# A change to a kernel

A Trainium2 kernel in raw Bass. Each change is traced through the code before it is run; then its result is given, and at the end why.

## The inputs

From the reference program:

~~~python
kernel_name = 'mk_gnn_preln_d1_gnn_r8_a14c38'
_drawn_inputs = setup_inputs
def setup_inputs(seed: int=0):
    np.random.seed(seed)
    _w = jnp.asarray
    def _rec_inputs():
        import jax
        import jax.numpy as jnp
        _gk = jax.random.key(seed)
        x = -0.000202 + 1 * jax.random.normal(jax.random.fold_in(_gk, 1), (6250, 128), jnp.float32)
        _s = jax.random.randint(jax.random.fold_in(_gk, 2), (50000,), 0, 6250, jnp.int32)
        _d = jax.random.randint(jax.random.fold_in(_gk, 3), (50000,), 0, 6250, jnp.int32)
        _loop = jnp.arange(6250, dtype=jnp.int32)
        src = jnp.concatenate([_s, _d, _loop])
        dst = jnp.concatenate([_d, _s, _loop])
        _o = jnp.argsort(dst, stable=True)
        src = src[_o]
        dst = dst[_o]
        edge_attr_128 = -8.16379e-05 + 0.999858 * jax.random.normal(jax.random.fold_in(_gk, 12), (106250, 128), jnp.float32)
        return (x, src, dst, edge_attr_128)
    x, src, dst, edge_attr_128 = _rec_inputs()
    def _L0_gnn_setup():
        import jax, jax.numpy as jnp
        import numpy as np
        N_NODES = 6250
        N_EDGES = 100000
        F_X = 128
        F_E = 128
        HIDDEN = 512
        F_OUT = 128
        key = jax.random.key(seed)
        k1, k2, k3, k4, k5, k6 = jax.random.split(key, 6)
        nodes = jax.random.normal(k1, (N_NODES, F_X), dtype=jnp.float32)
        edge_attr = jax.random.normal(k2, (N_EDGES, F_E), dtype=jnp.float32)
        senders = jax.random.randint(k3, (N_EDGES,), 0, N_NODES, dtype=jnp.int32)
        receivers = jax.random.randint(k4, (N_EDGES,), 0, N_NODES, dtype=jnp.int32)
        W1 = jax.random.normal(k5, (F_E + F_X, HIDDEN), dtype=jnp.float32) * (1.0 / np.sqrt(F_E + F_X))
        b1 = jnp.zeros((HIDDEN,), dtype=jnp.float32)
        W2 = jax.random.normal(k6, (HIDDEN, F_OUT), dtype=jnp.float32) * (1.0 / np.sqrt(HIDDEN))
        b2 = jnp.zeros((F_OUT,), dtype=jnp.float32)
        return {'nodes': nodes, 'edge_attr': edge_attr, 'senders': senders, 'receivers': receivers, 'W1': W1, 'b1': b1, 'W2': W2, 'b2': b2}
    _L0_gnn_all = _L0_gnn_setup()
    _L0_gnn_in = {k: v for k, v in _L0_gnn_all.items() if k in ('W1', 'b1', 'W2', 'b2')}
    del _L0_gnn_all
    return {'x': x, 'src': src, 'dst': dst, 'edge_attr_128': edge_attr_128, 'L0_gnn_W1': _L0_gnn_in['W1'], 'L0_gnn_b1': _L0_gnn_in['b1'], 'L0_gnn_W2': _L0_gnn_in['W2'], 'L0_gnn_b2': _L0_gnn_in['b2']}
def setup_inputs(seed=0):
    import zlib
    import numpy as np
    out = dict(_drawn_inputs(seed))
    spreads = {'L0_gnn_b1': (0.0, 0.1), 'L0_gnn_b2': (0.0, 0.1)}
    factors = {}
    for name, (base, spread) in spreads.items():
        noise = np.random.default_rng([zlib.crc32(name.encode()), seed]).standard_normal(out[name].shape)
        drawn = base * np.exp(spread * noise) if base else spread * noise
        out[name] = jnp.asarray(drawn.astype(out[name].dtype))
    for name, factor in factors.items():
        out[name] = (out[name] * factor).astype(out[name].dtype)
    return out
~~~

## The kernel

This version passes the check below. Parts that the changes do not touch are left out, as marked.

~~~python
from contextlib import ExitStack
import concourse.bass as bass
from concourse import mybir
P = 128
F32 = mybir.dt.float32
F32R = mybir.dt.float32r
I32 = mybir.dt.int32
ALU = mybir.AluOpType
ACT = mybir.ActivationFunctionType
AX_X = mybir.AxisListType.X
G = 3
CHUNK = P * G
W = 32
TILES = 4
ROUND = TILES * CHUNK
RING = 8
HOTS = 8
BLOCK = 2 * P
SLACK = 3 * CHUNK
WIDE = 512
CLEARS = 8
def graph_layer(nc, x, dst, edge_attr, W1, b1, W2, b2, out):
    N, F = x.shape
    E = edge_attr.shape[0]
    H = W1.shape[1]
    HT = H // P
    MEAN = E // N
    FULL = E // CHUNK
    REST = E - FULL * CHUNK
    GR = 7
    KREST = REST // GR
    NR = FULL // TILES
    NROUNDS = NR + 1
    NB = -(-N // BLOCK)
    NLAST = N - (NB - 1) * BLOCK
    NWIDE = -(-(N + W) // WIDE)
    CC = FULL - 2 * P
# ... lines 38 to 40 left out
    def rounds_by(b):
        if b >= NB - 1:
            return NROUNDS
        need = MEAN * BLOCK * (b + 1) + SLACK
        return min(-(-need // ROUND), NR)
    for b in range(NB - 1):
        assert ROUND * rounds_by(b) - SLACK >= MEAN * BLOCK * (b + 1) or rounds_by(b) == NROUNDS
    ROUNDS = [list(range(rounds_by(b - 1) if b else 0, rounds_by(b))) for b in range(NB)]
    assert max(len(r) for r in ROUNDS) <= 4
    def chunks_of(r):
        return [FULL] if r == NR else list(range(r * TILES, (r + 1) * TILES))
    def chunks_by(b):
        return min(rounds_by(b) * TILES, FULL) + (rounds_by(b) == NROUNDS)
    def width(b):
        return NLAST // 2 if isinstance(b, int) and b == NB - 1 else P
    ONES = 3
    NS = (NB + ONES) // 2
    assert (NB - ONES) % 2 == 0
    def blocks_of(s):
        if isinstance(s, int) and s < ONES:
            return [s]
        return [s * 2 - ONES, s * 2 - ONES + 1]
    def start_of(s):
        return s * BLOCK if isinstance(s, int) and s < ONES else s * (2 * BLOCK) - ONES * BLOCK
    def group_of(b):
        return b if b < ONES else (b + ONES) // 2
    def group1(k):
        b = k - 1
        return group_of(b) if b >= 0 and blocks_of(group_of(b))[-1] == b else None
    def group2(k):
        return group1(k - 1)
    EARLY = ONES
    FLAG = 19
    assert group1(FLAG) is not None and group2(FLAG) is None
    def cols_of(s):
        return sum(2 * width(b) for b in blocks_of(s))
    def place(b):
        first = BLOCK if b >= ONES and (b - ONES) % 2 else 0
        return slice(first, first + 2 * width(b))
    with ExitStack() as ctx:
        def sb(name, shape, dt=F32):
            return ctx.enter_context(nc.sbuf_tensor(name, shape, dt))
        def sem(name):
            return ctx.enter_context(nc.semaphore(name))
# ... lines 85 to 88 left out
        xs = sb("xs", [P, NB, 2 * F])
        onehot = sb("onehot", [P, HOTS, TILES * G, W])
        relA = sb("relA", [P, CHUNK])
        relB = sb("relB", [P, CHUNK])
# ... lines 93 to 97 left out
        colB = sb("colB", [P, 8])
# ... lines 99 to 105 left out
        ident = sb("ident", [P, P])
        sums = sb("sums", [P, 2, 4 * F])
        w1 = sb("w1", [P, 2, H])
        w1_hi = sb("w1_hi", [P, 2, H], F32R)
        w1_lo = sb("w1_lo", [P, 2, H], F32R)
# ... lines 111 to 124 left out
        hidden = sb("hidden", [P, HT, 2 * BLOCK])
        outrow = sb("outrow", [P, 2, 2 * F])
        early = hidden[:, :, :].rearrange("p t n -> p (t n)").bitcast(I32)
        dstA = early[:, 0:CHUNK]
        dstB = early[:, CHUNK:2 * CHUNK]
# ... lines 130 to 136 left out
        bank = [ctx.enter_context(nc.psum_tensor(f"bank{i}", [P, 512], F32)) for i in range(8)]
        sums_ps = bank[0]
        turn_ps = bank[1]
        tr_ps = bank[2]
        hid_ps = [bank[3], bank[4], bank[6], bank[7]]
        out_ps = bank[5]
        row_ps = bank[5]
        last_ps = turn_ps
        misc_ps = bank[7]
        dst_landed = [sem(f"dst_landed{i}") for i in range(4)]
        x_first_landed = sem("x_first_landed")
        x_next_landed = sem("x_next_landed")
        x_landed = [sem(f"x_landed{i}") for i in range(4)]
        x_last_landed = sem("x_last_landed")
        b1_landed = sem("b1_landed")
        b2_landed = sem("b2_landed")
        w1_landed = sem("w1_landed")
        w2_landed = sem("w2_landed")
        edges_landed = [sem(f"edges_landed{i}") for i in range(RING)]
        const_step = sem("const_step")
        ident_ready = sem("ident_ready")
        limit_ready = sem("limit_ready")
        iota_i_ready = sem("iota_i_ready")
        iota_ready = sem("iota_ready")
        agg_cleared = sem("agg_cleared")
        rel_ready = sem("rel_ready")
        rel_turned = sem("rel_turned")
        rel_copied = sem("rel_copied")
        bases_turned = sem("bases_turned")
        bases_ready = sem("bases_ready")
# ... lines 167 to 182 left out
        w1_hi_ready = sem("w1_hi_ready")
        w1_ready = sem("w1_ready")
# ... lines 185 to 189 left out
        hidden_summed = sem("hidden_summed")
        hidden_ready = sem("hidden_ready")
# ... lines 192 to 210 left out
        x_v = x[0:(NB - 1) * BLOCK, :].rearrange("(b p j) f -> p b (j f)", p=P, j=2)
# ... lines 212 to 216 left out
        def _(sp):
            def load(r):
                if r >= RING:
                    sp.wait_ge(round_summed, r - RING + 1)
                slot = r % RING
                if r == NR:
                    sp.dma_start(edges[0:KREST, slot, 0:GR * F], rest_v).then_inc(edges_landed[slot], 16)
                else:
                    sp.dma_start(edges[:, slot, :].rearrange("p (t n) -> p t n", t=TILES),
                                 rounds_v[:, r, :, :]).then_inc(edges_landed[slot], 16)
            def load_x(b):
                if b - 3 >= 4:
                    sp.wait_ge(x_landed[b % 4], 16 * ((b - 3) // 4))
                sp.dma_start(xs[:, b, :], x_v[:, b, :]).then_inc(x_landed[b % 4], 16)
            def store(n, s):
                sp.wait_ge(out_added, n + 1)
                bs = blocks_of(s)
                if isinstance(s, int) and s == NS - 1:
                    sp.dma_start(out_v[:, bs[0], :], outrow[:, 0, :]).then_inc(stored, 16)
                    sp.wait_ge(last_added, 1 if n < NS else 2)
                    sp.dma_start(out_last_v, outrow[0:width(NB - 1), 1, :]).then_inc(stored, 16)
                elif len(bs) == 1:
                    sp.dma_start(out_v[:, s, :], outrow[:, s % 2, :]).then_inc(stored_one[s % 2] if n < NS else stored, 16)
                else:
                    sp.dma_start(out_v[:, bass.ds(bs[0], 2), :], outrow[:, :, :]).then_inc(stored, 16)
            sp.dma_start(dstA[:, :], dst[0:P * CHUNK].rearrange("(c e) -> c e", e=CHUNK)).then_inc(dst_landed[0], 16)
            load(0)
            load(1)
            sp.dma_start(w1[:, :, :], W1.rearrange("(t p) h -> p t h", p=P)).then_inc(w1_landed, 16)
            load(2)
            sp.dma_start(xs[:, 1:3, :], x_v[:, 1:3, :]).then_inc(x_next_landed, 16)
            load(3)
            load(4)
            sp.dma_start(w2[:, :, :], W2.rearrange("(t p) f -> p t f", p=P)).then_inc(w2_landed, 16)
            for r in range(5, RING):
                load(r)
            for k in range(NB):
                if 3 <= k + 3 < NB - 1:
                    load_x(k + 3)
                if k + 3 == NB - 1:
                    sp.dma_start(xs[0:NLAST // 2, NB - 1, :], x_last_v).then_inc(x_last_landed, 16)
                early = k <= EARLY + 1
                if early and group2(k - 1) is not None:
# ... lines 260 to 265 left out
            store(NS - 2, NS - 2)
            sp.wait_ge(flag_ready, 1)
            again = sp.value_load(flag[0:1, 0:1], min_val=0, max_val=1)
            store(NS - 1, NS - 1)
            sp.wait_ge(stored, 16 * (NS - ONES + 1))
            with sp.If(again > 0):
                with sp.Fori(0, FULL) as c:
                    sp.wait_ge(wide_summed, c * NWIDE + 1)
                    sp.dma_start(edges[:, 0:1, 0:G * F], chunks_v[:, bass.ds(c, 1), :]).then_inc(wide_landed, 16)
                sp.wait_ge(wide_summed, FULL * NWIDE + 1)
                sp.dma_start(edges[0:KREST, 0, 0:GR * F], rest_v).then_inc(wide_landed, 16)
# ... lines 277 to 283 left out
        def _(pool):
            def spread(b):
                w, par = width(b), b % 2
                pool.wait_ge(stats_ready, b + 1)
                if b >= 2:
                    pool.wait_ge(xn_ready, b - 1)
                nc.gpsimd.tensor_scalar(var[0:w, par, :], meanvar[0:w, par, :, 1], 1e-5, None,
                                        ALU.add).then_inc(var_ready, 1)
                nc.gpsimd.tensor_scalar(negmean[0:w, par, :], meanvar[0:w, par, :, 0], -1.0, None,
                                        ALU.mult).then_inc(var_ready, 1)
                pool.wait_ge(var_ready, 2 * b + 2)
                nc.gpsimd.tensor_tensor(rstd[0:w, par, :], var[0:w, par, :], power[0:w, :], ALU.pow).then_inc(pow_ready, 1)
                pool.wait_ge(pow_ready, b + 1)
                nc.gpsimd.tensor_tensor(shift[0:w, par, :], negmean[0:w, par, :], rstd[0:w, par, :],
                                        ALU.mult).then_inc(rstd_ready, 1)
            nc.gpsimd.memset(ident[:, :], 0.0).then_inc(const_step, 1)
            nc.gpsimd.iota(iota_i[:, 0:WIDE], [[1, WIDE]], base=0, channel_multiplier=0).then_inc(iota_i_ready, 1)
            for i in range(3):
                nc.gpsimd.iota(limit_i[:, i:i + 1], [[0, 1]], base=i * P * CHUNK - SLACK,
                               channel_multiplier=CHUNK).then_inc(const_step, 1)
            nc.gpsimd.memset(power[:, :], -0.5).then_inc(const_step, 1)
            pool.wait_ge(const_step, 5)
            nc.gpsimd.affine_select(out=ident[:, :], in_=ident[:, :], compare_op=ALU.not_equal, fill=1.0,
                                    base=0, pattern=[[-1, P]], channel_multiplier=1).then_inc(ident_ready, 1)
            nc.gpsimd.tensor_copy(limit[:, :], limit_i[:, :]).then_inc(limit_ready, 1)
            n = NWIDE * WIDE // CLEARS
            def clear(first, last):
                for i in range(first, last):
                    nc.gpsimd.memset(aggT[:, i * n:(i + 1) * n], 0.0).then_inc(agg_cleared, 1)
            clear(0, 1)
            pool.wait_ge(rel_ready, 1)
            clear(1, 6)
            pool.wait_ge(rel_ready, 4)
            spread(0)
            clear(6, CLEARS)
            for b in range(1, NB):
                spread(b)
        @block.scalar
        def _(act):
            act.dma_start(xs[:, 0, :], x_v[:, 0, :]).then_inc(x_first_landed, 16)
            act.dma_start(dstB[:, :], dst[P * CHUNK:2 * P * CHUNK].rearrange("(c e) -> c e", e=CHUNK)
                          ).then_inc(dst_landed[1], 16)
            act.dma_start(dstC[:, :], dst[2 * P * CHUNK:FULL * CHUNK].rearrange("(c e) -> c e", e=CHUNK)
                          ).then_inc(dst_landed[2], 16)
            act.dma_start(dstD[:, :], dst[FULL * CHUNK:E].rearrange("(a e) -> a e", a=1)).then_inc(dst_landed[3], 16)
            act.dma_start(b1_row[:, :], b1.rearrange("(t p) -> t p", p=P)).then_inc(b1_landed, 16)
            act.dma_start(b2_all[:, :], b2.partition_broadcast(P)).then_inc(b2_landed, 16)
            def normalise(b):
                w, par = width(b), b % 2
                act.wait_ge(rstd_ready, b + 1)
                if b >= 2:
                    act.wait_ge(h_turned, b - 1)
                for j in range(2):
                    ins = nc.scalar.activation(xn[0:w, par, j, :], xs[0:w, b, j * F:(j + 1) * F], ACT.Relu,
                                               bias=shift[0:w, par, j:j + 1], scale=rstd[0:w, par, j:j + 1])
                ins.then_inc(xn_ready, 1)
            def h_out(b):
                w = width(b)
                act.wait_ge(h_turned, b + 1)
                nc.scalar.activation(hT_hi[:, b * BLOCK:b * BLOCK + 2 * w], tr_ps[:, 0:2 * w],
                                     ACT.Copy).then_inc(hT_hi_ready, 1)
            def copy_sums(k):
                act.wait_ge(round_summed, rounds_by(k))
                if k >= 2:
                    act.wait_ge(sums_turned, k - 1)
                rows, n = (W, F) if k == NB - 1 else (P, len(ROUNDS[k]) * F)
                nc.scalar.activation(sums[0:rows, k % 2, 0:n], sums_ps[0:rows, 0:n], ACT.Copy).then_inc(sums_copied, 1)
            def round_agg(b, added, halves, n):
                act.wait_ge(agg_added, added)
                if not (isinstance(n, int) and n == 0):
                    act.wait_ge(hidden_summed, n * HT)
                nc.scalar.activation(agg_hi[:, halves].rearrange("f (j p) -> f j p", j=2),
                                     aggT[:, bass.ds(b * BLOCK, halves.stop - halves.start)
                                          ].rearrange("f (p j) -> f j p", j=2), ACT.Copy).then_inc(agg_hi_ready, 1)
            def relu(n, s):
                cols = cols_of(s)
                for t in range(HT):
                    act.wait_ge(hidden_summed, n * HT + t + 1)
                    if t == 0 and not (isinstance(n, int) and n == 0):
                        act.wait_ge(out_summed, n)
                    nc.scalar.activation(hidden[:, t, 0:cols], hid_ps[t][:, 0:cols], ACT.Relu,
                                         bias=b1_col[:, t:t + 1]).then_inc(hidden_ready, 1)
            act.wait_ge(iota_i_ready, 1)
            nc.scalar.activation(iota[:, :], iota_i[:, 0:WIDE], ACT.Copy).then_inc(iota_ready, 1)
            act.wait_ge(w1_landed, 16)
            nc.scalar.activation(w1_hi[:, :, :], w1[:, :, :], ACT.Copy).then_inc(w1_hi_ready, 1)
            normalise(0)
            act.wait_ge(rel_turned, 3)
            act.wait_ge(rel_copied, 5)
            nc.scalar.activation(b1_col[:, :], misc_ps[:, 96:96 + HT], ACT.Copy).then_inc(b1_ready, 1)
            h_out(0)
            copy_sums(0)
            act.wait_ge(b1_ready, 1)
            for k in range(1, NB):
                early = k <= EARLY
                if 2 <= k <= EARLY + 1:
                    h_out(k - 1)
                if k >= EARLY + 2:
                    h_out(k)
                if not early:
                    copy_sums(k)
                if k == EARLY + 1:
                    h_out(k)
                round_agg(k - 1, chunks_by(k - 1), place(k - 1), group_of(k - 1))
                if group1(k) is not None:
                    relu(group1(k), group1(k))
                if k == 1:
                    normalise(1)
                if early:
                    copy_sums(k)
                    normalise(k + 1)
                if k == EARLY:
                    normalise(k + 2)
                if not early and k + 2 < NB:
                    normalise(k + 2)
            round_agg(NB - 1, FULL + 1, place(NB - 1), NS - 1)
            relu(NS - 1, NS - 1)
            act.wait_ge(flag_ready, 1)
            again = act.value_load(flag[0:1, 0:1], min_val=0, max_val=1)
            with act.If(again > 0):
                act.wait_ge(wide_added, FULL * NWIDE + NWIDE + 1)
                def again_group(n, s):
                    act.wait_ge(stored, 16 * (n - ONES + 1))
                    for i, b in enumerate(blocks_of(s)):
                        round_agg(b, FULL + 1, slice(i * BLOCK, i * BLOCK + 2 * width(b)), n)
                    relu(n, s)
# ... lines 410 to 415 left out
        def _(dve):
            links = [0]
            def link(ins):
                links[0] += 1
                ins.then_inc(vec_step, 1)
                dve.wait_ge(vec_step, links[0])
            def build(r):
                if r >= HOTS:
                    dve.wait_ge(round_summed, r - HOTS + 1)
                slot = r % HOTS
                if r == NR:
                    hot, of, p = onehot[0:KREST, slot, 0:GR, :], relT_rest[0:KREST, :], KREST
                else:
                    hot, p = onehot[:, slot, :, :], P
                    of = relT[:, r * TILES:(r + 1) * TILES, :].rearrange("p c g -> p (c g)")
                n = of.shape[-1]
                nc.vector.tensor_tensor(hot, of.unsqueeze(2).to_broadcast([p, n, W]),
                                        iota[0:p, 0:W].unsqueeze(1).to_broadcast([p, n, W]),
                                        ALU.is_equal).then_inc(onehot_ready, 1)
            def stats(b):
                w, par = width(b), b % 2
                if b == 0:
                    dve.wait_ge(x_first_landed, 16)
                elif b < 3:
                    dve.wait_ge(x_next_landed, 16)
                elif b == NB - 1:
                    dve.wait_ge(x_last_landed, 16)
                else:
                    dve.wait_ge(x_landed[b % 4], 16 * ((b - 3) // 4 + 1))
                for j in range(2):
                    nc.vector.bn_stats(halves[0:w, par, j, :], xs[0:w, b, j * F:(j + 1) * F]).then_inc(halves_ready, 1)
                if b >= 2:
                    dve.wait_ge(rstd_ready, b - 1)
                dve.wait_ge(halves_ready, 2 * b + 2)
                for j in range(2):
                    ins = nc.vector.bn_aggr(meanvar[0:w, par, j, :], halves[0:w, par, j, :])
                ins.then_inc(stats_ready, 1)
            def add_b2(b):
                w = width(b)
                dve.wait_ge(xn_ready, b + 1)
                if b == 0:
                    dve.wait_ge(b2_landed, 16)
                r = xs[0:w, b, :].rearrange("p (j f) -> p j f", j=2)
                nc.vector.tensor_tensor(r, r, b2_all[0:w, :].unsqueeze(1).to_broadcast([w, 2, F]),
                                        ALU.add).then_inc(residual_ready, 1)
            def rest_of_h(b):
                w = width(b)
                dve.wait_ge(hT_hi_ready, b + 1)
                cols = slice(b * BLOCK, b * BLOCK + 2 * w)
                nc.vector.tensor_tensor(hT_lo[:, cols], tr_ps[:, 0:2 * w], hT_hi[:, cols].bitcast(F32),
                                        ALU.subtract).then_inc(hT_lo_ready, 1)
            def rest_of_agg(n, b, halves):
                dve.wait_ge(agg_hi_ready, n + 1)
                split = lambda t: t.rearrange("f (j p) -> f j p", j=2)
                nc.vector.tensor_tensor(split(agg_lo[:, halves]),
                                        aggT[:, bass.ds(b * BLOCK, halves.stop - halves.start)
                                             ].rearrange("f (p j) -> f j p", j=2),
                                        split(agg_hi[:, halves].bitcast(F32)), ALU.subtract).then_inc(agg_lo_ready, 1)
            def finish(n, s):
# ... lines 475 to 495 left out
                else:
                    ins = nc.vector.tensor_tensor(outrow[:, :, :], out_ps[:, :].rearrange("p (b f) -> p b f", b=2),
                                                  xs[:, bass.ds(bs[0], 2), :], ALU.add)
                ins.then_inc(out_added, 1)
            def load_bases(k):
                first, last = (chunks_by(k - 1) if k else 0), chunks_by(k)
                _, bases = nc.values_load_multi_w_load_instructions(
                    base_tab[0:1, first:last], engines=[dve.engine], min_val=0, max_val=N - 1,
                    skip_runtime_bounds_check_because="clamped when written")
                return bases
            def add_sums(k, bases):
                first, last = (chunks_by(k - 1) if k else 0), chunks_by(k)
                dve.wait_ge(sums_turned, k + 1)
                if k:
                    dve.wait_ge(agg_added, first)
                order = list(range(first, last, 2)) + list(range(first + 1, last, 2))
                for n, c in enumerate(order):
                    if c == first + 1:
                        dve.wait_ge(agg_added, first + n)
                    win = aggT[:, bass.ds(bases[c - first], W)]
                    at = (c - first) * W
                    nc.vector.tensor_tensor(win, turn_ps[:, at:at + W], win, ALU.add).then_inc(agg_added, 1)
            def relative(i, d, col, rel):
                dve.wait_ge(dst_landed[i], 16)
                link(nc.vector.tensor_copy(col[:, 0:1], d[:, 0:1]))
                nc.vector.tensor_scalar(rel[:, :], d[:, :], col[:, 0:1], None, ALU.subtract).then_inc(rel_ready, 1)
            def turned_ab(i, done, first=0, last=P):
                nc.vector.tensor_copy(
                    relT[:, i * P + first:i * P + last, :].rearrange("p c g -> p g c"),
                    hid_ps[i][:, 0:G * P].rearrange("p (g c) -> p g c", c=P)[:, :, first:last]).then_inc(done, 1)
            def turned_cd(done):
                nc.vector.tensor_copy(relT[:, 2 * P:FULL, :].rearrange("p c g -> p g c"),
                                      misc_ps[:, 0:G * CC].rearrange("p (g c) -> p g c", c=CC)).then_inc(done, 1)
                nc.vector.tensor_copy(relT_rest[0:KREST, :], misc_ps[0:KREST, 64:64 + GR]).then_inc(done, 1)
            def overrun_top(col, rel):
                link(nc.vector.tensor_reduce(col[:, 1:2], rel[:, :], AX_X, ALU.max))
            def overrun_low(col, rel):
                link(nc.vector.tensor_reduce(col[:, 2:3], rel[:, :], AX_X, ALU.min))
            def overrun_limit(col, lim):
                if lim is None:
                    link(nc.vector.tensor_scalar(col[:, 3:4], col[:, 0:1], float(-MEAN), float(FULL * CHUNK - SLACK),
                                                 ALU.mult, ALU.add))
                else:
                    link(nc.vector.scalar_tensor_tensor(col[:, 3:4], col[:, 0:1], float(-MEAN), lim, ALU.mult, ALU.add))
                link(nc.vector.scalar_tensor_tensor(col[:, 4:5], col[:, 2:3], -1.0, col[:, 3:4], ALU.mult, ALU.max))
                nc.vector.scalar_tensor_tensor(col[:, 5:6], col[:, 1:2], float(-(W - 1)), col[:, 4:5], ALU.add,
                                               ALU.max).then_inc(overrun_ready, 1)
            relative(0, dstA, colA, relA)
            dve.wait_ge(rel_turned, 1)
            turned_ab(0, rel_copied, 0, 4 * TILES)
            dve.wait_ge(rel_copied, 1)
            dve.wait_ge(iota_ready, 1)
            for r in ROUNDS[0]:
                build(r)
            turned_ab(0, rel_copied, 4 * TILES, P)
            relative(1, dstB, colB, relB)
            relative(2, dstC, colC, relC)
            relative(3, dstD, colD, relD)
            dve.wait_ge(bases_turned, 1)
            nc.vector.tensor_scalar(base_tab[:, 0:P], row_ps[0:1, 0:P], 0.0, float(N - 1), ALU.max,
                                    ALU.min).then_inc(bases_ready, 1)
            stats(0)
            dve.wait_ge(w1_hi_ready, 1)
            nc.vector.tensor_tensor(w1_lo[:, :, :], w1[:, :, :], w1_hi[:, :, :].bitcast(F32),
                                    ALU.subtract).then_inc(w1_ready, 1)
            dve.wait_ge(rel_turned, 2)
            turned_ab(1, rel_copied)
            dve.wait_ge(rel_turned, 3)
            turned_cd(rel_copied)
            dve.wait_ge(bases_turned, 2)
            nc.vector.tensor_scalar(base_tab[:, P:FULL], row_ps[0:1, P:FULL], 0.0, float(N - 1), ALU.max,
                                    ALU.min).then_inc(bases_ready, 1)
            nc.vector.tensor_scalar(base_tab[:, FULL:FULL + 1], colD[:, 0:1], 0.0, float(N - 1), ALU.max,
                                    ALU.min).then_inc(bases_ready, 1)
            rest_of_h(0)
            dve.wait_ge(rel_copied, 5)
            build(ROUNDS[1][0])
            stats(1)
            stats(2)
            dve.wait_ge(bases_ready, 3)
            bases = load_bases(0)
            for k in range(1, NB):
                if 2 <= k <= EARLY + 1:
                    rest_of_h(k - 1)
                if k == 1:
                    dve.wait_ge(agg_cleared, CLEARS)
                add_sums(k - 1, bases)
                if k >= EARLY + 1:
                    rest_of_h(k)
                if k == 1:
                    for r in ROUNDS[1][1:]:
                        build(r)
                rest_of_agg(k - 1, k - 1, place(k - 1))
                if k + 1 < NB:
# ... lines 590 to 641 left out
            with dve.If(again > 0):
# ... lines 643 to 655 left out
                def wide(c, of, p, g):
                    with dve.Fori(0, NWIDE) as j:
                        n = c * NWIDE + j
                        dve.wait_ge(wide_added, n + 1)
                        nc.vector.tensor_scalar(wide_dst[0:p, 0:g], of, wide_base[0:p, bass.ds(j, 1)], None,
                                                ALU.subtract).then_inc(wide_dst_ready, 1)
                        dve.wait_ge(wide_dst_ready, n + 1)
                        dve.wait_ge(wide_summed, n + 1)
# ... lines 664 to 673 left out
                def again_group(n, s):
                    for i, b in enumerate(blocks_of(s)):
                        rest_of_agg(NB + b, b, slice(i * BLOCK, i * BLOCK + 2 * width(b)))
                    finish(n, s)
# ... lines 678 to 680 left out
                    again_group(NS + s, s)
                again_group(2 * NS - 1, NS - 1)
        @block.tensor
        def _(pe):
            def turn_ab(i, rel):
                for g in range(G):
                    ins = nc.tensor.transpose(hid_ps[i][:, g * P:(g + 1) * P], rel[:, g:CHUNK:G], ident[:, :])
                return ins
            def turn_cd():
                for g in range(G):
                    nc.tensor.transpose(misc_ps[:, g * CC:(g + 1) * CC], relC[:, g:CHUNK:G], ident[0:CC, 0:CC])
                for g in range(GR):
                    ins = nc.tensor.transpose(misc_ps[0:KREST, 64 + g:65 + g], relD[0:1, g:REST:GR], ident[0:1, 0:1])
                return ins
            def turn_column_a(i):
                return nc.tensor.transpose(row_ps[0:1, 0:P], colA[:, i:i + 1], ident[:, :])
            def turn_columns_bc(i):
                nc.tensor.transpose(row_ps[0:1, P:2 * P], colB[:, i:i + 1], ident[:, :])
                return nc.tensor.transpose(row_ps[0:1, 2 * P:FULL], colC[:, i:i + 1], ident[0:CC, 0:CC])
            def sum_rounds(k, first=0, last=4):
                if k >= 1 and first == 0:
                    pe.wait_ge(sums_copied, k)
                for i, r in list(enumerate(ROUNDS[k]))[first:last]:
                    slot, hots = r % RING, r % HOTS
                    cols = slice(i * F, (i + 1) * F)
                    pe.wait_ge(edges_landed[slot], 16 * (r // RING + 1))
                    pe.wait_ge(onehot_ready, r + 1)
                    if r == NR:
                        for g in range(GR):
                            ins = nc.tensor.matmul(sums_ps[0:W, cols], onehot[0:KREST, hots, g, :],
                                                   edges[0:KREST, slot, g * F:(g + 1) * F], start=(g == 0),
                                                   stop=(g == GR - 1))
                    else:
                        for g in range(G):
                            for t in range(TILES):
                                e = t * G + g
                                ins = nc.tensor.matmul(sums_ps[t * W:(t + 1) * W, cols], onehot[:, hots, e, :],
                                                       edges[:, slot, e * F:(e + 1) * F], start=(g == 0),
                                                       stop=(g == G - 1))
                    ins.then_inc(round_summed, 1)
            def turn_sums(k):
                pe.wait_ge(sums_copied, k + 1)
                if k >= 1:
                    pe.wait_ge(agg_added, chunks_by(k - 1))
                rows = W if k == NB - 1 else P
                for i in range(len(ROUNDS[k])):
                    ins = nc.tensor.transpose(turn_ps[:, i * F:i * F + rows], sums[0:rows, k % 2, i * F:(i + 1) * F],
                                              ident[0:rows, 0:rows])
                ins.then_inc(sums_turned, 1)
            def turn_x(b):
                w, par = width(b), b % 2
                pe.wait_ge(xn_ready, b + 1)
                if b >= 1:
                    pe.wait_ge(hT_lo_ready, b)
                for j in range(2):
                    ins = nc.tensor.transpose(tr_ps[:, j * w:(j + 1) * w], xn[0:w, par, j, :], ident[0:w, 0:w])
                ins.then_inc(h_turned, 1)
            def layer1_h(n, s):
                cols = cols_of(s)
                here = bass.ds(start_of(s), cols)
                if not (isinstance(n, int) and n == 0):
                    pe.wait_ge(hidden_ready, n * HT)
                if isinstance(n, int) and n < NS:
                    pe.wait_ge(hT_lo_ready, blocks_of(s)[-1] + 1)
                for t in range(HT):
                    to = slice(t * P, (t + 1) * P)
                    products = ((w1_hi, hT_hi), (w1_hi, hT_lo), (w1_lo, hT_hi))
                    for i, (wt, v) in enumerate(products):
                        nc.tensor.matmul(hid_ps[t][:, 0:cols], wt[:, 1, to], v[:, here], start=(i == 0), stop=False)
            def layer1_agg(n, s, done):
                cols = cols_of(s)
                pe.wait_ge(agg_lo_ready, done)
                for t in range(HT):
                    to = slice(t * P, (t + 1) * P)
                    products = ((w1_hi, agg_hi), (w1_hi, agg_lo), (w1_lo, agg_hi))
                    for i, (wt, v) in enumerate(products):
                        ins = nc.tensor.matmul(hid_ps[t][:, 0:cols], wt[:, 0, to], v[:, 0:cols], start=False, stop=(i == 2))
                    ins.then_inc(hidden_summed, 1)
            def layer2(n, s):
                if not (isinstance(n, int) and n == 0):
                    pe.wait_ge(out_added, n)
                ends = isinstance(s, int) and s == NS - 1
                at = 0
                for i, b in enumerate(blocks_of(s)):
                    w = width(b)
                    o = last_ps if ends and i else out_ps[:, 2 * i * F:2 * (i + 1) * F]
                    if ends and i and n >= NS:
                        pe.wait_ge(last_added, 1)
                    for j in range(2):
                        for t in range(HT):
                            if i == 0 and j == 0:
                                pe.wait_ge(hidden_ready, n * HT + t + 1)
                            ins = nc.tensor.matmul(o[0:w, j * F:(j + 1) * F], hidden[:, t, at:at + w], w2[:, t, :],
                                                   start=(t == 0), stop=(t == HT - 1))
                        at += w
                    if ends and i == 0:
                        ins.then_inc(out_summed, 1)
                ins.then_inc(last_summed if ends else out_summed, 1)
            pe.wait_ge(ident_ready, 1)
            pe.wait_ge(rel_ready, 1)
            turn_ab(0, relA).then_inc(rel_turned, 1)
            turn_column_a(0).then_inc(bases_turned, 1)
            sum_rounds(0, 0, 2)
            pe.wait_ge(rel_ready, 2)
            turn_ab(1, relB).then_inc(rel_turned, 1)
            pe.wait_ge(rel_ready, 4)
            pe.wait_ge(b1_landed, 16)
            nc.tensor.transpose(misc_ps[:, 96:96 + HT], b1_row[:, :], ident[0:HT, 0:HT])
            turn_cd().then_inc(rel_turned, 1)
            pe.wait_ge(bases_ready, 1)
            turn_columns_bc(0).then_inc(bases_turned, 1)
            sum_rounds(0, 2, 3)
            turn_x(0)
            sum_rounds(0, 3, 4)
            turn_sums(0)
            for k in range(1, NB):
                one, two = group1(k), group2(k)
                if k == 1:
                    pe.wait_ge(w1_ready, 1)
                    pe.wait_ge(rel_copied, 5)
                    pe.wait_ge(b1_ready, 1)
                if k == 2:
                    pe.wait_ge(w2_landed, 16)
                    pe.wait_ge(bases_ready, 2)
                if k == FLAG + 1:
                    pe.wait_ge(over_read, 1)
                if k <= EARLY:
                    sum_rounds(k, 0, 1)
                    if two is not None:
                        layer2(two, two)
                        sum_rounds(k, 1, 2)
                    layer1_h(one, one)
                    layer1_agg(one, one, blocks_of(one)[-1] + 1)
                    sum_rounds(k, 1 if two is None else 2, 4)
                    turn_x(k)
                    turn_sums(k)
                else:
                    sum_rounds(k)
                    if k == EARLY + 1:
                        turn_x(k)
                    if two is not None:
                        layer2(two, two)
                    if one is not None:
                        layer1_h(one, one)
                    turn_sums(k)
                    if k + 1 < NB:
# ... lines 827 to 839 left out
            with pe.If(again > 0):
# ... lines 841 to 845 left out
                pe.wait_ge(wide_copied, 4)
                nc.tensor.transpose(row_ps[0:1, 0:P], colA[:, 0:1], ident[:, :]).then_inc(wide_summed, 1)
                def wide(c, kp, gs):
                    with pe.Fori(0, NWIDE) as j:
                        n = c * NWIDE + j
                        pe.wait_ge(wide_landed, 16 * (c + 1))
                        pe.wait_ge(wide_hot_ready, n + 1)
                        for g in range(gs):
                            ins = nc.tensor.matmul(sums_ps[:, :], edges[0:kp, 0, g * F:(g + 1) * F],
                                                   wide_hot[0:kp, g * WIDE:(g + 1) * WIDE], start=(g == 0),
                                                   stop=(g == gs - 1))
                        ins.then_inc(wide_summed, 1)
# ... lines 858 to 860 left out
                def again_group(n, s):
                    layer1_h(n, s)
                    layer1_agg(n, s, NB + blocks_of(s)[-1] + 1)
                    layer2(n, s)
# ... lines 865 to 869 left out
_INS = ["x", "dst", "edge_attr_128", "L0_gnn_W1", "L0_gnn_b1", "L0_gnn_W2", "L0_gnn_b2"]
def kernel(**inputs):
# ... lines 872 to 877 left out
    for name in _INS:
        a = _np.ascontiguousarray(inputs[name])
        arrays[f"in_{name}"] = a
        args.append(nc.dram_tensor(f"in_{name}", a.shape, _mybir.dt.from_np(a.dtype), kind="ExternalInput").ap())
    out = nc.dram_tensor("out_rows", inputs["x"].shape, F32, kind="ExternalOutput").ap()
# ... lines 883 to 886 left out
~~~

## The check

Each version is built for the chip and then run in the instruction-level simulator with its race detector on. The run must end, and the outputs must be finite and agree with the reference within bounds. A version can fail by a data race, a semaphore race, a deadlock, NaN or inf, wrong values, a read of memory that it has not written, or a refusal by the build. The simulator fills memory that was never written with NaN and refuses most reads of bytes that still belong to an earlier tile.

## Change 1, to the kernel above

~~~diff
--- before.py
+++ after.py
@@ -74,6 +74,9 @@
     assert group1(FLAG) is not None and group2(FLAG) is None
     def cols_of(s):
         return sum(2 * width(b) for b in blocks_of(s))
+    def bank_of(s):
+        first = BLOCK if isinstance(s, int) and s < ONES and s % 2 else 0
+        return slice(first, first + cols_of(s))
     def place(b):
         first = BLOCK if b >= ONES and (b - ONES) % 2 else 0
         return slice(first, first + 2 * width(b))
@@ -142,7 +145,8 @@
         out_ps = bank[5]
         row_ps = bank[5]
         last_ps = turn_ps
-        misc_ps = bank[7]
+        rel_ps = [hid_ps[0], turn_ps]
+        misc_ps = bank[5][:, 384:512]
         dst_landed = [sem(f"dst_landed{i}") for i in range(4)]
         x_first_landed = sem("x_first_landed")
         x_next_landed = sem("x_next_landed")
@@ -150,7 +154,7 @@
         x_last_landed = sem("x_last_landed")
         b1_landed = sem("b1_landed")
         b2_landed = sem("b2_landed")
-        w1_landed = sem("w1_landed")
+        w1_landed = [sem(f"w1_landed{i}") for i in range(2)]
         w2_landed = sem("w2_landed")
         edges_landed = [sem(f"edges_landed{i}") for i in range(RING)]
         const_step = sem("const_step")
@@ -228,6 +232,8 @@
                 if b - 3 >= 4:
                     sp.wait_ge(x_landed[b % 4], 16 * ((b - 3) // 4))
                 sp.dma_start(xs[:, b, :], x_v[:, b, :]).then_inc(x_landed[b % 4], 16)
+            def load_w1(half):
+                sp.dma_start(w1[:, half, :], W1[half * P:(half + 1) * P, :]).then_inc(w1_landed[half], 16)
             def store(n, s):
                 sp.wait_ge(out_added, n + 1)
                 bs = blocks_of(s)
@@ -241,10 +247,11 @@
                     sp.dma_start(out_v[:, bass.ds(bs[0], 2), :], outrow[:, :, :]).then_inc(stored, 16)
             sp.dma_start(dstA[:, :], dst[0:P * CHUNK].rearrange("(c e) -> c e", e=CHUNK)).then_inc(dst_landed[0], 16)
             load(0)
+            load_w1(1)
+            sp.dma_start(xs[:, 1:3, :], x_v[:, 1:3, :]).then_inc(x_next_landed, 16)
             load(1)
-            sp.dma_start(w1[:, :, :], W1.rearrange("(t p) h -> p t h", p=P)).then_inc(w1_landed, 16)
+            load_w1(0)
             load(2)
-            sp.dma_start(xs[:, 1:3, :], x_v[:, 1:3, :]).then_inc(x_next_landed, 16)
             load(3)
             load(4)
             sp.dma_start(w2[:, :, :], W2.rearrange("(t p) f -> p t f", p=P)).then_inc(w2_landed, 16)
@@ -310,13 +317,12 @@
             def clear(first, last):
                 for i in range(first, last):
                     nc.gpsimd.memset(aggT[:, i * n:(i + 1) * n], 0.0).then_inc(agg_cleared, 1)
-            clear(0, 1)
-            pool.wait_ge(rel_ready, 1)
-            clear(1, 6)
-            pool.wait_ge(rel_ready, 4)
+            clear(0, 2)
             spread(0)
+            clear(2, 6)
+            spread(1)
             clear(6, CLEARS)
-            for b in range(1, NB):
+            for b in range(2, NB):
                 spread(b)
         @block.scalar
         def _(act):
@@ -361,40 +367,37 @@
                     act.wait_ge(hidden_summed, n * HT + t + 1)
                     if t == 0 and not (isinstance(n, int) and n == 0):
                         act.wait_ge(out_summed, n)
-                    nc.scalar.activation(hidden[:, t, 0:cols], hid_ps[t][:, 0:cols], ACT.Relu,
+                    nc.scalar.activation(hidden[:, t, 0:cols], hid_ps[t][:, bank_of(s)], ACT.Relu,
                                          bias=b1_col[:, t:t + 1]).then_inc(hidden_ready, 1)
+            def round_w1(half):
+                act.wait_ge(w1_landed[half], 16)
+                nc.scalar.activation(w1_hi[:, half, :], w1[:, half, :], ACT.Copy).then_inc(w1_hi_ready, 1)
             act.wait_ge(iota_i_ready, 1)
             nc.scalar.activation(iota[:, :], iota_i[:, 0:WIDE], ACT.Copy).then_inc(iota_ready, 1)
-            act.wait_ge(w1_landed, 16)
-            nc.scalar.activation(w1_hi[:, :, :], w1[:, :, :], ACT.Copy).then_inc(w1_hi_ready, 1)
             normalise(0)
+            round_w1(1)
+            h_out(0)
+            round_w1(0)
             act.wait_ge(rel_turned, 3)
             act.wait_ge(rel_copied, 5)
             nc.scalar.activation(b1_col[:, :], misc_ps[:, 96:96 + HT], ACT.Copy).then_inc(b1_ready, 1)
-            h_out(0)
+            normalise(1)
+            h_out(1)
             copy_sums(0)
+            normalise(2)
             act.wait_ge(b1_ready, 1)
             for k in range(1, NB):
                 early = k <= EARLY
-                if 2 <= k <= EARLY + 1:
-                    h_out(k - 1)
-                if k >= EARLY + 2:
+                if k >= 2:
                     h_out(k)
                 if not early:
                     copy_sums(k)
-                if k == EARLY + 1:
-                    h_out(k)
                 round_agg(k - 1, chunks_by(k - 1), place(k - 1), group_of(k - 1))
                 if group1(k) is not None:
                     relu(group1(k), group1(k))
-                if k == 1:
-                    normalise(1)
                 if early:
                     copy_sums(k)
-                    normalise(k + 1)
-                if k == EARLY:
-                    normalise(k + 2)
-                if not early and k + 2 < NB:
+                if k + 2 < NB:
                     normalise(k + 2)
             round_agg(NB - 1, FULL + 1, place(NB - 1), NS - 1)
             relu(NS - 1, NS - 1)
@@ -522,11 +525,15 @@
             def turned_ab(i, done, first=0, last=P):
                 nc.vector.tensor_copy(
                     relT[:, i * P + first:i * P + last, :].rearrange("p c g -> p g c"),
-                    hid_ps[i][:, 0:G * P].rearrange("p (g c) -> p g c", c=P)[:, :, first:last]).then_inc(done, 1)
+                    rel_ps[i][:, 0:G * P].rearrange("p (g c) -> p g c", c=P)[:, :, first:last]).then_inc(done, 1)
             def turned_cd(done):
                 nc.vector.tensor_copy(relT[:, 2 * P:FULL, :].rearrange("p c g -> p g c"),
                                       misc_ps[:, 0:G * CC].rearrange("p (g c) -> p g c", c=CC)).then_inc(done, 1)
                 nc.vector.tensor_copy(relT_rest[0:KREST, :], misc_ps[0:KREST, 64:64 + GR]).then_inc(done, 1)
+            def rest_of_w1(half):
+                dve.wait_ge(w1_hi_ready, 2 - half)
+                nc.vector.tensor_tensor(w1_lo[:, half, :], w1[:, half, :], w1_hi[:, half, :].bitcast(F32),
+                                        ALU.subtract).then_inc(w1_ready, 1)
             def overrun_top(col, rel):
                 link(nc.vector.tensor_reduce(col[:, 1:2], rel[:, :], AX_X, ALU.max))
             def overrun_low(col, rel):
@@ -541,23 +548,26 @@
                 nc.vector.scalar_tensor_tensor(col[:, 5:6], col[:, 1:2], float(-(W - 1)), col[:, 4:5], ALU.add,
                                                ALU.max).then_inc(overrun_ready, 1)
             relative(0, dstA, colA, relA)
+            stats(0)
             dve.wait_ge(rel_turned, 1)
             turned_ab(0, rel_copied, 0, 4 * TILES)
             dve.wait_ge(rel_copied, 1)
             dve.wait_ge(iota_ready, 1)
-            for r in ROUNDS[0]:
-                build(r)
+            build(0)
+            build(1)
+            relative(1, dstB, colB, relB)
             turned_ab(0, rel_copied, 4 * TILES, P)
-            relative(1, dstB, colB, relB)
             relative(2, dstC, colC, relC)
             relative(3, dstD, colD, relD)
+            rest_of_w1(1)
+            rest_of_h(0)
             dve.wait_ge(bases_turned, 1)
             nc.vector.tensor_scalar(base_tab[:, 0:P], row_ps[0:1, 0:P], 0.0, float(N - 1), ALU.max,
                                     ALU.min).then_inc(bases_ready, 1)
-            stats(0)
-            dve.wait_ge(w1_hi_ready, 1)
-            nc.vector.tensor_tensor(w1_lo[:, :, :], w1[:, :, :], w1_hi[:, :, :].bitcast(F32),
-                                    ALU.subtract).then_inc(w1_ready, 1)
+            for r in ROUNDS[0][2:]:
+                build(r)
+            stats(1)
+            rest_of_w1(0)
             dve.wait_ge(rel_turned, 2)
             turned_ab(1, rel_copied)
             dve.wait_ge(rel_turned, 3)
@@ -567,20 +577,17 @@
                                     ALU.min).then_inc(bases_ready, 1)
             nc.vector.tensor_scalar(base_tab[:, FULL:FULL + 1], colD[:, 0:1], 0.0, float(N - 1), ALU.max,
                                     ALU.min).then_inc(bases_ready, 1)
-            rest_of_h(0)
+            stats(2)
             dve.wait_ge(rel_copied, 5)
             build(ROUNDS[1][0])
-            stats(1)
-            stats(2)
+            rest_of_h(1)
             dve.wait_ge(bases_ready, 3)
             bases = load_bases(0)
             for k in range(1, NB):
-                if 2 <= k <= EARLY + 1:
-                    rest_of_h(k - 1)
                 if k == 1:
                     dve.wait_ge(agg_cleared, CLEARS)
                 add_sums(k - 1, bases)
-                if k >= EARLY + 1:
+                if k >= 2:
                     rest_of_h(k)
                 if k == 1:
                     for r in ROUNDS[1][1:]:
@@ -684,7 +691,7 @@
         def _(pe):
             def turn_ab(i, rel):
                 for g in range(G):
-                    ins = nc.tensor.transpose(hid_ps[i][:, g * P:(g + 1) * P], rel[:, g:CHUNK:G], ident[:, :])
+                    ins = nc.tensor.transpose(rel_ps[i][:, g * P:(g + 1) * P], rel[:, g:CHUNK:G], ident[:, :])
                 return ins
             def turn_cd():
                 for g in range(G):
@@ -736,25 +743,29 @@
                     ins = nc.tensor.transpose(tr_ps[:, j * w:(j + 1) * w], xn[0:w, par, j, :], ident[0:w, 0:w])
                 ins.then_inc(h_turned, 1)
             def layer1_h(n, s):
-                cols = cols_of(s)
-                here = bass.ds(start_of(s), cols)
-                if not (isinstance(n, int) and n == 0):
+                cols = bank_of(s)
+                here = bass.ds(start_of(s), cols_of(s))
+                if not isinstance(n, int) or n >= NS:
                     pe.wait_ge(hidden_ready, n * HT)
+                elif n >= 2:
+                    pe.wait_ge(hidden_ready, (n if n >= ONES else n - 1) * HT)
                 if isinstance(n, int) and n < NS:
                     pe.wait_ge(hT_lo_ready, blocks_of(s)[-1] + 1)
                 for t in range(HT):
                     to = slice(t * P, (t + 1) * P)
                     products = ((w1_hi, hT_hi), (w1_hi, hT_lo), (w1_lo, hT_hi))
                     for i, (wt, v) in enumerate(products):
-                        nc.tensor.matmul(hid_ps[t][:, 0:cols], wt[:, 1, to], v[:, here], start=(i == 0), stop=False)
+                        nc.tensor.matmul(hid_ps[t][:, cols], wt[:, 1, to], v[:, here], start=(i == 0), stop=False)
             def layer1_agg(n, s, done):
                 cols = cols_of(s)
                 pe.wait_ge(agg_lo_ready, done)
+                if isinstance(n, int) and 0 < n < ONES:
+                    pe.wait_ge(hidden_ready, n * HT)
                 for t in range(HT):
                     to = slice(t * P, (t + 1) * P)
                     products = ((w1_hi, agg_hi), (w1_hi, agg_lo), (w1_lo, agg_hi))
                     for i, (wt, v) in enumerate(products):
-                        ins = nc.tensor.matmul(hid_ps[t][:, 0:cols], wt[:, 0, to], v[:, 0:cols], start=False, stop=(i == 2))
+                        ins = nc.tensor.matmul(hid_ps[t][:, bank_of(s)], wt[:, 0, to], v[:, 0:cols], start=False, stop=(i == 2))
                     ins.then_inc(hidden_summed, 1)
             def layer2(n, s):
                 if not (isinstance(n, int) and n == 0):
@@ -780,27 +791,34 @@
             pe.wait_ge(rel_ready, 1)
             turn_ab(0, relA).then_inc(rel_turned, 1)
             turn_column_a(0).then_inc(bases_turned, 1)
-            sum_rounds(0, 0, 2)
+            sum_rounds(0, 0, 1)
+            turn_x(0)
             pe.wait_ge(rel_ready, 2)
             turn_ab(1, relB).then_inc(rel_turned, 1)
+            pe.wait_ge(rel_copied, 2)
+            pe.wait_ge(w1_ready, 1)
+            layer1_h(0, 0)
+            sum_rounds(0, 1, 2)
             pe.wait_ge(rel_ready, 4)
             pe.wait_ge(b1_landed, 16)
+            pe.wait_ge(bases_ready, 1)
             nc.tensor.transpose(misc_ps[:, 96:96 + HT], b1_row[:, :], ident[0:HT, 0:HT])
             turn_cd().then_inc(rel_turned, 1)
-            pe.wait_ge(bases_ready, 1)
             turn_columns_bc(0).then_inc(bases_turned, 1)
             sum_rounds(0, 2, 3)
-            turn_x(0)
+            turn_x(1)
+            layer1_h(1, 1)
             sum_rounds(0, 3, 4)
+            pe.wait_ge(rel_copied, 3)
             turn_sums(0)
             for k in range(1, NB):
                 one, two = group1(k), group2(k)
                 if k == 1:
-                    pe.wait_ge(w1_ready, 1)
+                    pe.wait_ge(w1_ready, 2)
+                if k == 2:
+                    pe.wait_ge(w2_landed, 16)
                     pe.wait_ge(rel_copied, 5)
                     pe.wait_ge(b1_ready, 1)
-                if k == 2:
-                    pe.wait_ge(w2_landed, 16)
                     pe.wait_ge(bases_ready, 2)
                 if k == FLAG + 1:
                     pe.wait_ge(over_read, 1)
@@ -809,15 +827,14 @@
                     if two is not None:
                         layer2(two, two)
                         sum_rounds(k, 1, 2)
-                    layer1_h(one, one)
                     layer1_agg(one, one, blocks_of(one)[-1] + 1)
                     sum_rounds(k, 1 if two is None else 2, 4)
-                    turn_x(k)
+                    turn_x(k + 1)
                     turn_sums(k)
+                    if k == 1:
+                        layer1_h(2, 2)
                 else:
                     sum_rounds(k)
-                    if k == EARLY + 1:
-                        turn_x(k)
                     if two is not None:
                         layer2(two, two)
                     if one is not None:
~~~

### Trace

1. Hunks in order.
- `bank_of(s)`: columns 0:256 for s=0 and s=2, 256:512 for s=1, and 0:cols for later groups.
- `rel_ps = [hid_ps[0], turn_ps]` moves the second relative turn from bank 4 to bank 1. `misc_ps` moves from bank 7 to bank 5, columns 384:512; `row_ps` and `out_ps` are also bank 5.
- `w1_landed` becomes two semaphores, and w1 loads by halves, half 1 first. The xs[1:3] load moves earlier.
- Pool: clears and spreads are reordered, and two `rel_ready` waits go.
- ACT: `relu` reads `bank_of(s)`; `round_w1` works by halves; `h_out` and `normalise` run earlier.
- DVE: `turned_ab` uses `rel_ps`, `rest_of_w1` is new, and the prologue is reordered.
- PE: `layer1_h(0)` and `layer1_h(1)` move into the prologue and `layer1_h(2)` to the end of k=1. `turn_x` runs one block ahead. Several waits move.

2. Constants: FULL=276, REST=266, KREST=38, NR=69, NB=25, NS=14, CC=20. rounds_by gives 4, 7, 10, 13 for b=0..3. ROUNDS[0]=0..3 and ROUNDS[1]=4..6. group1(1..3)=0,1,2; group1(4) is None; group1(5)=3.

3. w1 halves. Half 1 loads `W1[128:256]`, the same rows as t=1 of the old rearrangement. ACT runs `round_w1(1)` then `round_w1(0)`, so `w1_hi_ready` 1 means half 1. DVE waits `2 - half`, which is 1 for half 1 and 2 for half 0. PE waits `w1_ready` 1 before `layer1_h(0,0)`, which reads only `wt[:, 1, to]`, and 2 at k=1 before `layer1_agg` reads half 0. This closes.

4. Could the prologue deadlock? Stats(0) → spread(0) → normalise(0). PE runs round 0 with build(0), then turn_x(0) with xn_ready 1. ACT h_out(0) gives hT_hi_ready 1 and DVE rest_of_h(0) gives hT_lo_ready 1. PE's `rel_copied` 2 comes from the second `turned_ab(0)`, before those. Then layer1_h(0) and round 1 with build(1) proceed. The `bases_ready` 1 wait is met after rest_of_h(0). turn_cd gives rel_turned 3, and DVE then reaches rel_copied 5. ACT reads b1, runs normalise(1), PE runs turn_x(1), ACT h_out(1) and DVE rest_of_h(1) follow, and layer1_h(1) is released. DVE reaches rest_of_h(1) after stats(2), which asks only rstd_ready 1. No cycle here.

5. k=1 and beyond. turn_sums(0) needs sums_copied 1, from round_summed 4. layer1_agg(0) needs agg_lo_ready 1, after add_sums(0) and 8 clears. turn_x(2) needs xn_ready 3, from normalise(2) in the ACT prologue. layer1_h(2,2) needs hidden_ready 4 (n-1=1, times HT=4) and hT_lo_ready 3. The latter comes from rest_of_h(2) at DVE k=2, after add_sums(1), whose sums_turned 2 PE issued just before. At k=2, turn_x(3) uses normalise(3) from ACT k=1. No cycle. The k≥4 look-ahead turn is partly left out.

6. Bank 1. `turn_ab(1)` writes turn_ps and DVE copies it out with rel_copied 3. PE waits rel_copied 3 before turn_sums(0). Bank 3: PE waits rel_copied 2 before layer1_h(0) overwrites the A turn. Both are ordered.

7. Bank 5, now holding both misc and row. turn_column_a writes row 0:128; DVE reads it and raises bases_ready 1; PE waits bases_ready 1 before the b1 transpose. That pair is ordered. What follows is `turn_cd().then_inc(rel_turned, 1)` and at once `turn_columns_bc(0).then_inc(bases_turned, 1)`.
- PE writes row_ps[0:1, 128:276], which is bank 5, quadrant 0.
- DVE passes `dve.wait_ge(rel_turned, 3)`, and turned_cd reads misc_ps[:, 0:60] and misc_ps[0:38, 64:71]. These are bank 5 columns 384:444 and 448:455, quadrant 0 included.

Does anything order the two? The increment to rel_turned 3 is on turn_cd, ahead of turn_columns_bc. DVE waits `bases_turned` 2 only after turned_cd. PE does not wait rel_copied 5 until k=2. Nothing orders the write with the read. The columns are disjoint, but the Trainium skill's PSUM page says two engines on one bank × quadrant collide even at different addresses. Before the change these were banks 5 and 7.

8. A second pair in bank 5. ACT waits rel_copied 5 and reads misc_ps[:, 96:100]. DVE, having raised rel_copied 5, waits bases_turned 2 (normally met by then) and reads row_ps[0:1, 128:276]. ACT and DVE are released into one bank × quadrant together, with no wait between them. The same page counts read against read as a collision too. Layer 2 is safe: PE waits rel_copied 5, b1_ready and bases_ready 2 at k=2.

9. Half-banks in hid_ps. layer1_h(0,0) leaves open sums at columns 0:256 of banks 3, 4, 6 and 7. layer1_h(1,1) then issues `start=(i == 0)` on columns 256:512 of the same banks, all 128 partitions. Does the second start disturb the first group? The Trainium skill's PSUM page says a first matmul clears the written bits of the whole 2 KiB bank on the quadrants written, leaving the data. Group 0's bits are therefore clear when layer1_agg(0,0) arrives with `start=False`. Its first product overwrites the h contribution instead of adding. Rows of block 0 lose the x half of layer 1.

10. The same happens again. layer1_h(2,2) starts on 0:256 at the end of k=1, while group 1's h sums wait at 256:512. layer1_agg(1,1) at k=2 then overwrites them. Group 2's own agg has no start in between: layer1_h(3) comes at k=5, so group 2's bits stay set. Blocks 0 and 1 would come out finite and wrong.

11. Reads of hidden banks by relu: layer1_agg(1) waits hidden_ready 4 and layer1_agg(2) waits 8, so PE does not write a bank while relu reads its other half. layer1_h(2) waits 4. At k=5 layer1_h(3) waits 12. These are ordered.

12. Pool. spread(1) precedes the last clears and needs only stats(1). The DVE add waits all 8 clears. The removed rel_ready waits guarded no data that Pool reads or writes here. No fault.

13. Weighing. Two faults stand. The unordered bank 5 accesses of steps 7 and 8 occur in the prologue and would be reported there, provided the detector judges PSUM by bank. The cleared written bits of step 9 are certain on every schedule, but would show only in the final comparison, as wrong rows of blocks 0 and 1. The expected first report is the PSUM bank conflict in bank 5; wrong values are the next possibility.

Verdict before the run: it fails with a data race (chance of passing: 3 in 100).

### Result

The version failed with a data race.

~~~text
PsumBankConflict: PSUM bank conflict (core 0): DVE READ(bank5) and the earlier PE WRITE(bank5) both use PSUM bank 5, partitions 0-31, and nothing orders them: the earlier instruction is PE instruction #57 and engine DVE is only synchronized with PE instructions through #56.
Prior Instruction I-3998 :  PE Matmult out=[dt.float32@bank5_set+128:[[512, 1], [1, 128]]] in=[dt.float32@ident_set:[[128, 128], [1, 128]], dt.float32@colB_set:[[8, 128], [1, 1]]] start_tensor_calc=True stop_tensor_calc=True is_transpose=True tile_size=(128, 32) tile_position=(0, 0) 
Current Instruction I-1154 : DVE TensorCopy wait:S[rel_turned]>=3 out=[dt.float32@relT_set+768:[[828, 128], [1, 3], [3, 20]]] in=[dt.float32@bank5_set+384:[[512, 128], [1, 60]]]  update:S[rel_copied]++1
~~~

## Trying a fix

Step 7 found the reported pair: PE #57 writes colB into bank 5 columns 128:256 after `turn_cd`, while DVE reads 60 columns from 384, synchronized only through #56. Step 8's read pair needs ordering as well. Steps 9 and 10 name hidden openings that clear bits; both must be cured too.

~~~diff
--- before.py
+++ after.py
@@ -573,4 +573,5 @@
             dve.wait_ge(rel_turned, 3)
             turned_cd(rel_copied)
+            dve.wait_ge(b1_ready, 1)
             dve.wait_ge(bases_turned, 2)
             nc.vector.tensor_scalar(base_tab[:, P:FULL], row_ps[0:1, P:FULL], 0.0, float(N - 1), ALU.max,
@@ -749,5 +750,5 @@
                     pe.wait_ge(hidden_ready, n * HT)
                 elif n >= 2:
-                    pe.wait_ge(hidden_ready, (n if n >= ONES else n - 1) * HT)
+                    pe.wait_ge(hidden_ready, n * HT)
                 if isinstance(n, int) and n < NS:
                     pe.wait_ge(hT_lo_ready, blocks_of(s)[-1] + 1)
@@ -756,5 +757,6 @@
                     products = ((w1_hi, hT_hi), (w1_hi, hT_lo), (w1_lo, hT_hi))
                     for i, (wt, v) in enumerate(products):
-                        nc.tensor.matmul(hid_ps[t][:, cols], wt[:, 1, to], v[:, here], start=(i == 0), stop=False)
+                        nc.tensor.matmul(hid_ps[t][:, cols], wt[:, 1, to], v[:, here],
+                                         start=(i == 0 and not (isinstance(n, int) and n == 1)), stop=False)
             def layer1_agg(n, s, done):
                 cols = cols_of(s)
@@ -804,6 +806,6 @@
             pe.wait_ge(bases_ready, 1)
             nc.tensor.transpose(misc_ps[:, 96:96 + HT], b1_row[:, :], ident[0:HT, 0:HT])
+            turn_columns_bc(0).then_inc(bases_turned, 1)
             turn_cd().then_inc(rel_turned, 1)
-            turn_columns_bc(0).then_inc(bases_turned, 1)
             sum_rounds(0, 2, 3)
             turn_x(1)
@@ -832,5 +834,5 @@
                     turn_x(k + 1)
                     turn_sums(k)
-                    if k == 1:
+                    if k == 2:
                         layer1_h(2, 2)
                 else:
~~~

All bank 5 turns now precede `rel_turned` 3, and `b1_ready` separates the ACT and DVE reads. Group 1 opens on bits that group 0's start cleared. Group 2 opens after group 1 is summed and read; `turn_sums(2)` already follows that relu through `sums_copied` 3, so no cycle appears. The remaining risks are how the check treats an opening matmul with `start=False`, and conflicts that rest on left-out lines. A pass is more likely than not. Chance of passing: 75 in 100.

The patched version stopped with an error in the simulator.

~~~text
RuntimeError: I-4165: start=False matmul into bank3 outside an open accumulation group in that PSUM bank (none started, already stopped, or the data belongs to another group): missing start=True?
~~~

### A second try, on top of the first

The bank 5 cure worked as far as the run went, because PE reaches `layer1_h(1, 1)`'s matmuls only after `rest_of_h(1)`, which follows both DVE reads. The patch for the hidden banks fell short. I-4165 is a `start=False` matmul into bank3. The first such one is `layer1_agg(1, 1)`'s first product on columns 256:512: `layer1_agg(0, 0)` has already issued `stop=True` in that bank. The check wants an open accumulation group in that PSUM bank, and none is left. A `start=True` on group 1's opening product would clear group 0's bits before `layer1_agg(0, 0)`. The change's early `layer1_h(1, 1)` sets this off. This repair starts group 1 only after group 0 is summed and read, while group 0 keeps its early opening. The end of k=1 supplies that, just as k=2 does for group 2.

~~~diff
--- before.py
+++ after.py
@@ -749,5 +749,5 @@
                 if not isinstance(n, int) or n >= NS:
                     pe.wait_ge(hidden_ready, n * HT)
-                elif n >= 2:
+                elif n >= 1:
                     pe.wait_ge(hidden_ready, n * HT)
                 if isinstance(n, int) and n < NS:
@@ -757,6 +757,5 @@
                     products = ((w1_hi, hT_hi), (w1_hi, hT_lo), (w1_lo, hT_hi))
                     for i, (wt, v) in enumerate(products):
-                        nc.tensor.matmul(hid_ps[t][:, cols], wt[:, 1, to], v[:, here],
-                                         start=(i == 0 and not (isinstance(n, int) and n == 1)), stop=False)
+                        nc.tensor.matmul(hid_ps[t][:, cols], wt[:, 1, to], v[:, here], start=(i == 0), stop=False)
             def layer1_agg(n, s, done):
                 cols = cols_of(s)
@@ -810,5 +809,4 @@
             sum_rounds(0, 2, 3)
             turn_x(1)
-            layer1_h(1, 1)
             sum_rounds(0, 3, 4)
             pe.wait_ge(rel_copied, 3)
@@ -834,6 +832,6 @@
                     turn_x(k + 1)
                     turn_sums(k)
-                    if k == 2:
-                        layer1_h(2, 2)
+                    if k < EARLY:
+                        layer1_h(k, k)
                 else:
                     sum_rounds(k)
~~~

Each early group now starts after the preceding one has finished in the same banks, so no bits are lost and every `start=False` product has an open group. At the end of k=1, `hidden_ready` 4 precedes the `sums_copied` 2 that `turn_sums(1)` already waited for, so the new wait adds no cycle. Group 1 gives up its prologue opening. Left-out buffer uses under the reordered turns and clears remain the chief risk. Chance of passing: 83 in 100.

The patched version passed the check.

The pass confirms the bank 5 order and the hidden groups opened one after another; no run tested either hunk alone, nor a chip. It cures both faults but gives up the prologue opening of group 1 and moves group 2's to k=2. `layer1_agg`'s `hidden_ready` wait is now redundant. The second try's "The first such one" is false: `layer1_h(0, 0)` issues `start=False` products into bank3 earlier, inside its open group.

## Why change 1 failed

The rule that decides the first fault is the Trainium skill's PSUM page: two engines are kept apart by bank × quadrant, not by address. In the passing kernel `misc_ps` was `bank[7]` and `row_ps` was bank 5, so the same issue order was harmless.

The second fault rests on the same page: a start clears the written bits of the whole bank on its quadrants. Before the change `layer1_agg` directly followed `layer1_h` for the early groups 0 to 2, so no other group's start fell between them. The check adds that a `start=False` product needs an open accumulation group in that PSUM bank.

On a chip the accesses can overlap; the page gives `PSUM_COLLISION` and wrong read data. That is not run.

The trace in hindsight. Step 7 decided it, with the exact pair of the message. Step 8's ACT and DVE pair is real in the code, but no run reported it; the wait on `b1_ready` orders it. Steps 9 and 10 agree with the skill page, but no run showed their wrong values: the first run stopped in bank 5, and the second at `layer1_agg(1, 1)`'s first `start=False` product. The patched version has one group open at a time in the hidden banks.

False: step 4, stats(2) "asks only rstd_ready 1"; it also waits `x_next_landed` 16 and `halves_ready` 6, which changes no verdict. The doubt in step 13 about bank-wise judging is settled by the message. Step 13's claim that the cleared bits "would show only in the final comparison" is not borne out: the second run's message shows that the check refuses a `start=False` matmul outside an open group or onto data of another group, so it may stop at the matmul itself.

To carry over. When a PSUM scratch area moves into a bank that another buffer uses, check that every access to a bank and quadrant is ordered with every access to it by another engine, reads against reads included, and not only with those to its own columns. When an accumulation group moves earlier, check that its start falls in no bank × quadrant where another group still has products to add.
